# A change to a kernel

A Trainium2 kernel in raw Bass. Each change is traced through the code before it is run; then its result is given, and at the end why.

## The inputs

From the reference program:

~~~python
kernel_name = 'mk_decoder_postln_d1_seqx_r8_95b9ea'
~~~

The reference program's inputs, by name, type and shape:

~~~text
x: float32 [16, 56, 256]
ctx_2048: float32 [16, 1500, 256]
mask_BxS2_ik0: int32 [16, 1500]
L0_attn_Wq: float32 [256, 256]
L0_attn_bq: float32 [256]
L0_attn_Wk: float32 [256, 128]
L0_attn_bk: float32 [128]
L0_attn_Wv: float32 [256, 128]
L0_attn_bv: float32 [128]
L0_attn_Wo: float32 [256, 256]
L0_attn_bo: float32 [256]
L0_attn_Wr: float32 [256, 16]
L0_attn_br: float32 [16]
L0_xattn_Wq: float32 [256, 256]
L0_xattn_bq: float32 [256]
L0_xattn_Wk: float32 [256, 256]
L0_xattn_bk: float32 [256]
L0_xattn_Wv: float32 [256, 256]
L0_xattn_bv: float32 [256]
L0_xattn_Wo: float32 [256, 256]
L0_xattn_bo: float32 [256]
L0_xattn_ln_gamma: float32 [256]
L0_xattn_ln_beta: float32 [256]
L0_xattn_residual_scale: float32 []
L0_ffn_weight_up: float32 [1024, 256]
L0_ffn_weight_down: float32 [256, 1024]
L0_ffn_norm_weight: float32 [256]
L0_ffn_gamma: float32 [256]
~~~

## The kernel

This version passes the check below. Parts that the changes do not touch are left out, as marked.

~~~python
from contextlib import ExitStack
import numpy as np
import concourse.bass as bass
from concourse import mybir
F32 = mybir.dt.float32
F32R = mybir.dt.float32r
BF16 = mybir.dt.bfloat16
I32 = mybir.dt.int32
ALU = mybir.AluOpType
ACT = mybir.ActivationFunctionType
AX = mybir.AxisListType
B, SEQ, D = 16, 56, 256
CTX = 1500
NH, HD = 16, 16
NKV = 8
HID = 1024
TOPK = SEQ // 2
TILES = B // 2
SLOT = 64
KD = D // 128
CT = 125
NT = CTX // CT
NCH = 3
CH = CTX // NCH
TPC = NT // NCH
QUAD = 4 * SEQ
HQ = 2 * QUAD
SCALE = float(HD) ** -0.5
CLIP = 50.0
EXP_MAX = float(np.exp(np.float64(CLIP)))
EXP_MIN = float(np.exp(np.float64(-CLIP)))
NEG = -1e30
MAGIC = 1.5 * 2.0 ** 23
QB = 127.0
R_BQK, R_BO1, R_BO2, R_LNG, R_LNB, R_NW, R_FG = 0, 384, 640, 896, 1152, 1408, 1664
R_ALL = 1920
C_BV1, C_BQ2, C_BK2, C_BV2, C_BR, C_RS = 0, 2, 6, 8, 10, 11
C_ALL = 12
K_ID, K_D8, K_D4, K_DJ, K_DH, K_COS, K_SIN = 0, 128, 136, 140, 142, 158, 174
K_ALL = 190
LAG = 4
def spread(ap, axis, n):
    ap = ap.unsqueeze(axis)
    shape = list(ap.shape)
    shape[axis] = n
    return ap.to_broadcast(shape)
def build(nc, x, xT, ctxT, mask, w_qk, w_v, w_r, w_o, w_q2, w_k2, w_v2, w_o2, w_up, w_down,
          rows, cols, consts, out):
    with ExitStack() as ctx:
        def sb(name, shape, dt=F32):
            return ctx.enter_context(nc.sbuf_tensor(name, shape, dt))
        def sem(name):
            return ctx.enter_context(nc.semaphore(name))
        SC = ctx.enter_context(nc.psum_tensor("SC", [128, 2, 2, 512], F32))
        ACC = ctx.enter_context(nc.psum_tensor("ACC", [128, 2, 512], F32))
        W0 = ctx.enter_context(nc.psum_tensor("W0", [128, 512], F32))
        W1 = ctx.enter_context(nc.psum_tensor("W1", [128, 512], F32))
        W = [W0, W1]
        kc = sb("kc", [128, K_ALL])
        ident = kc[:, K_ID:K_ID + 128]
        d8 = kc[:, K_D8:K_D8 + 8]
        d4 = kc[:, K_D4:K_D4 + 4]
        dj = kc[:, K_DJ:K_DJ + 2]
        dh = kc[:, K_DH:K_DH + 16]
        rc = sb("rc", [128, R_ALL])
        cc = sb("cc", [128, C_ALL])
        ident_b = sb("ident_b", [128, 128], BF16)
        ones = sb("ones", [128, 64])
        ones_b = sb("ones_b", [64, 64], BF16)
        half = sb("half", [128, 1])
        mark = sb("mark", [1, 2])
        pbuf = sb("pbuf", [128, 4 * 2 * HQ])
        wqk, wv, wr, wo, wq2 = (
            pbuf[:, KD * o:KD * (o + n)].rearrange("p (k n) -> p k n", k=KD)
            for o, n in ((0, 384), (384, 128), (512, 32), (544, D), (800, 512)))
# ... lines 76 to 86 left out
        nbr = sb("nbr", [128, 1])
# ... lines 88 to 90 left out
        x1_all = sb("x1_all", [128, TILES, D])
        q2_all = sb("q2_all", [128, TILES, 4, 128])
# ... lines 93 to 96 left out
        kst = [sb(f"kst{i}", [128, 4, CTX], F32R) for i in range(2)]
# ... lines 98 to 103 left out
        raw = [v2[i][:, :, :].rearrange("p a n -> p (a n)") for i in range(2)]
        at = [0]
        def cut(n):
            i, o = at[0] // (NT * D), at[0] % (NT * D)
            if o + n > NT * D:
                i, o = i + 1, 0
            at[0] = i * NT * D + o + n
            return raw[i][:, o:o + n]
        xTt = cut(KD * 128).rearrange("p (k n) -> p k n", k=KD)
        xt = cut(D)
        xb = cut(D)
        qk = cut(384)
        rcos = cut(384)
        qkr = cut(384)
        er = cut(64)
        sg = [cut(SEQ + 4) for _ in range(3)]
        m8 = cut(8)
        qT = cut(256).rearrange("p (j n) -> p j n", j=2)
        pe = cut(2 * NKV * SLOT)
        pe4 = pe.rearrange("p (g j k) -> p g j k", g=NKV, j=2)[:, :, :, 0:SEQ]
        pe3 = pe.rearrange("p (h k) -> p h k", k=SLOT)[:, :, 0:SEQ]
        st_max = cut(16)
        st_sum = cut(16)
        st_rec = cut(16)
        oT = cut(256).rearrange("p (j n) -> p j n", j=2)
        y1 = cut(D)
        stats = cut(6)
        aggr = cut(2)
        veps = cut(1)
        rstd = cut(1)
        x1T = cut(256).rearrange("p (j n) -> p j n", j=2)
# ... lines 135 to 148 left out
        kbd = sb("kbd", [128, 2, NKV * SEQ])
        pT = sb("pT", [128, NKV, 128])
        vbd = sb("vbd", [128, 2, NKV, 32])
        negm = sb("negm", [64, SEQ], BF16)
        drop = sb("drop", [64, NH, SEQ], BF16)
# ... lines 154 to 167 left out
        x_in = sem("x_in")
        xT_in = sem("xT_in")
# ... lines 170 to 182 left out
        qk_ready = sem("qk_ready")
        rv_ready = sem("rv_ready")
        qk_biased = sem("qk_biased")
        er_ready = sem("er_ready")
        vbd_ready = sem("vbd_ready")
        rope_cos = sem("rope_cos")
        rope_sin = sem("rope_sin")
        roped = sem("roped")
        qT_ready = sem("qT_ready")
        kT_ready = sem("kT_ready")
        qT_copied = sem("qT_copied")
        kbd_ready = sem("kbd_ready")
        sig_plus = sem("sig_plus")
        sig_ready = sem("sig_ready")
        top8 = sem("top8")
        top8_out = sem("top8_out")
        negm_ready = sem("negm_ready")
        drop_ready = sem("drop_ready")
        s1_ready = sem("s1_ready")
        s1_max = sem("s1_max")
        s1_sub = sem("s1_sub")
        p1_exp = sem("p1_exp")
        p1_sum = sem("p1_sum")
        p1_rec = sem("p1_rec")
        p1_norm = sem("p1_norm")
        pT_ready = sem("pT_ready")
        pT_copied = sem("pT_copied")
        oT_ready = sem("oT_ready")
        oT_copied = sem("oT_copied")
        o1_ready = sem("o1_ready")
        xb_ready = sem("xb_ready")
        y1_ready = sem("y1_ready")
        y1_stats = sem("y1_stats")
        y1_aggr = sem("y1_aggr")
        y1_veps = sem("y1_veps")
        y1_rstd = sem("y1_rstd")
        x1_ready = sem("x1_ready")
        x1T_ready = sem("x1T_ready")
        x1T_copied = sem("x1T_copied")
        q2_ready = sem("q2_ready")
        q2_copied = sem("q2_copied")
# ... lines 224 to 263 left out
        def _(sp):
# ... lines 265 to 282 left out
            def load_context(b, c, slot):
                sp.dma_start(craw[:, slot, :, :],
                             ctxT[bass.ds(b, 1), :, c * CH:(c + 1) * CH].rearrange(
                                 "o (k p) n -> p (o k) n", p=128)).then_inc(c_in[c], 16)
# ... lines 287 to 290 left out
            sp.dma_start(xTt, xT[:, 0:128].rearrange("(k p) n -> p k n", p=128)).then_inc(xT_in, 16)
            sp.dma_start(xt, x[0, :, :]).then_inc(x_in, 16)
            with sp.Fori(1, TILES) as t:
                sp.wait_ge(rv_ready, t)
                sp.dma_start(xTt, xT[:, bass.ds(t * 128, 128)].rearrange(
                    "(k p) n -> p k n", p=128)).then_inc(xT_in, 16)
                sp.wait_ge(xb_ready, t)
                sp.dma_start(xt, x[bass.ds(t, 1), :, :].rearrange("o p n -> p (o n)")).then_inc(x_in, 16)
            def next_chunks(b, par, first=0):
                for c in range(first, NCH):
                    sp.wait_ge(clo_ready, b * NCH + (c - 1))
                    load_context(b, c, (par * NCH + c) % 2)
# ... lines 303 to 314 left out
        def _(te):
            te.wait_ge(set_ones, 3)
            te.wait_ge(wq_abs, 2)
            te.matmul(W0[0:64, 0:2], ones[:, :], wsum[:, :], start=True, stop=True).then_inc(den_ready, 1)
            te.matmul(W0[64:128, 0:2], ones[:, :], wsum[:, :], start=True, stop=True).then_inc(wq_sum, 1)
            te.wait_ge(wq_mean, 1)
            def stage1(t):
                te.wait_ge(xT_in, t * 16 + 16)
                for k in range(KD):
                    mm = te.matmul(W0[:, 0:384], xTt[:, k, :], wqk[:, k, :], start=k == 0, stop=k == KD - 1)
                mm.then_inc(qk_ready, 1)
                for b in range(2):
                    for k in range(KD):
                        te.matmul(W1[32 * b:32 * b + 32, 0:SLOT], wr[:, k, :],
                                  xTt[:, k, SLOT * b:SLOT * b + SLOT], start=k == 0, stop=k == KD - 1)
                for b in range(2):
                    for k in range(KD):
                        for j in range(2):
                            mm = te.matmul(W1[SLOT * j:SLOT * j + SLOT, 128 + 128 * b:256 + 128 * b],
                                           xTt[:, k, SLOT * b:SLOT * b + SLOT],
                                           wv[:, k, :], start=k == 0, stop=k == KD - 1)
                mm.then_inc(rv_ready, 1)
                te.wait_ge(roped, t + 1)
                for j in range(2):
                    mm = te.transpose(W0[:, 128 * j:128 * j + 128], qkr[:, 128 * j:128 * j + 128], ident)
                mm.then_inc(qT_ready, 1)
                te.wait_ge(er_ready, t + 1)
                te.wait_ge(vbd_ready, t * 2 + 2)
                te.transpose(W1[:, 0:128], qkr[:, 256:384], ident).then_inc(kT_ready, 1)
                te.wait_ge(qT_copied, t + 1)
                te.wait_ge(kbd_ready, t * 2 + 2)
                te.wait_ge(drop_ready, t + 1)
                for j in range(2):
                    for b in range(2):
                        o = W[j][SLOT * b:SLOT * b + SLOT, 0:NKV * SEQ]
                        te.matmul(o, qT[:, j, SLOT * b:SLOT * b + SLOT], kbd[:, b, :], start=True, stop=False)
                        mm = te.matmul(o, ones_b[32 * b:32 * b + 32, :],
                                       drop[32 * b:32 * b + 32, NKV * j:NKV * j + NKV, :],
                                       start=False, stop=True)
                    mm.then_inc(s1_ready, 1)
                te.wait_ge(s1_sub, t * 2 + 2)
                te.wait_ge(p1_norm, t + 1)
                for g in range(NKV):
                    mm = te.transpose(W[g // 4][:, 128 * (g % 4):128 * (g % 4) + 128],
                                      pe[:, 128 * g:128 * g + 128], ident)
                    if g % 4 == 3:
                        mm.then_inc(pT_ready, 1)
                te.wait_ge(pT_copied, t * 2 + 2)
                for g in range(NKV):
                    for b in range(2):
                        c = 128 * (g // 4) + SLOT * b
                        mm = te.matmul(W0[32 * (g % 4):32 * (g % 4) + 32, c:c + SLOT], vbd[:, b, g, :],
                                       pT[:, g, SLOT * b:SLOT * b + SLOT], start=True, stop=True)
                mm.then_inc(oT_ready, 1)
                te.wait_ge(oT_copied, t * 2 + 2)
                for k in range(KD):
                    mm = te.matmul(W1[:, 0:D], oT[:, k, :], wo[:, k, :], start=k == 0, stop=k == KD - 1)
                mm.then_inc(o1_ready, 1)
                te.wait_ge(x1_ready, t * 2 + 2)
                for j in range(KD):
                    mm = te.transpose(W0[:, 128 * j:128 * j + 128], y1[:, 128 * j:128 * j + 128], ident)
                mm.then_inc(x1T_ready, 1)
                te.wait_ge(x1T_copied, t + 1)
                for q in range(4):
                    for k in range(KD):
                        mm = te.matmul(W1[:, 128 * q:128 * q + 128], wq2[:, k, 128 * q:128 * q + 128],
                                       x1T[:, k, :], start=k == 0, stop=k == KD - 1)
                mm.then_inc(q2_ready, 1)
                te.wait_ge(q2_copied, t * 4 + 4)
            te.wait_ge(wself_in, 96)
            te.wait_ge(const_in, 64)
            with te.Fori(0, TILES) as t:
                stage1(t)
# ... lines 388 to 514 left out
        def _(se):
            def stage1(t):
                se.wait_ge(rv_ready, t + 1)
                se.activation(er[0:64, :], W1[0:64, 0:SLOT], ACT.Exp, bias=nbr[0:64, :], scale=-1.0)\
                  .then_inc(er_ready, 1)
                se.wait_ge(qT_ready, t + 1)
                se.copy(qT.rearrange("p j n -> p (j n)"), W0[:, 0:256]).then_inc(qT_copied, 1)
                se.wait_ge(s1_sub, t * 2 + 2)
                se.activation(pe3, pe3, ACT.Exp, scale=SCALE).then_inc(p1_exp, 1)
                se.wait_ge(pT_ready, t * 2 + 2)
                se.copy(pT[:, 0:4, :].rearrange("p g n -> p (g n)"), W0[:, :]).then_inc(pT_copied, 1)
                se.wait_ge(oT_ready, t + 1)
                for j in range(2):
                    se.activation(oT[:, j, :], W0[:, 128 * j:128 * j + 128], ACT.Identity,
                                  bias=cc[:, C_BV1 + j:C_BV1 + j + 1]).then_inc(oT_copied, 1)
                se.wait_ge(x1T_ready, t + 1)
                se.copy(x1T.rearrange("p j n -> p (j n)"), W0[:, 0:256]).then_inc(x1T_copied, 1)
                se.wait_ge(q2_ready, t + 1)
                for q in range(4):
                    se.activation(q2_all[:, bass.ds(t, 1), q, :].rearrange("p o n -> p (o n)"),
                                  W1[:, 128 * q:128 * q + 128], ACT.Identity,
                                  bias=cc[:, C_BQ2 + q:C_BQ2 + q + 1]).then_inc(q2_copied, 1)
            se.wait_ge(set_cols, 2)
            with se.Fori(0, TILES) as t:
                stage1(t)
# ... lines 540 to 602 left out
        def _(ge):
            ge.memset(ones[:, :], 1.0).then_inc(set_ones, 1)
            ge.memset(ones_b[:, :], 1.0).then_inc(set_ones, 1)
            ge.memset(half[:, :], -0.5).then_inc(set_ones, 1)
            ge.wait_ge(set_ones, 3)
            with ge.Fori(0, TILES) as t:
                ge.wait_ge(negm_ready, t + 1)
                ge.tensor_tensor(drop[:, :, :], spread(negm[:, :], 1, NH), spread(dh[0:64, :], 2, SEQ),
                                 ALU.mult).then_inc(drop_ready, 1)
                ge.wait_ge(y1_veps, t + 1)
                ge.tensor_tensor(rstd, veps, half[:, :], ALU.pow).then_inc(y1_rstd, 1)
            def split_low(m, par, c):
                ge.wait_ge(chi_ready, m * NCH + (c + 1))
                ge.tensor_tensor(clo[:, c, :, :], craw[:, (par * NCH + c) % 2, :, :], chi[:, c, :, :].bitcast(F32), ALU.subtract)\
                  .then_inc(clo_ready, 1)
# ... lines 618 to 648 left out
        def _(ve):
# ... lines 650 to 682 left out
            def wait_apart(semaphore, value):
                ve.wait_ge(semaphore, value)
                ve.tensor_copy(mark[:, 1:2], mark[:, 0:1])
            def stage1(t):
                ve.wait_ge(qk_ready, t + 1)
                ve.tensor_tensor(qk, W0[:, 0:384], rc[:, R_BQK:R_BQK + 384], ALU.add).then_inc(qk_biased, 1)
                ve.wait_ge(qk_biased, t + 1)
                heads = "p (h d) -> p h d"
                q3, c3, r3 = (a.rearrange(heads, d=HD) for a in (qk, rcos, qkr))
                cos = kc[:, K_COS:K_COS + HD]
                ve.tensor_tensor(c3, q3, spread(cos, 1, 24), ALU.mult).then_inc(rope_cos, 1)
                for h in range(2):
                    o, i = (slice(0, 8), slice(8, 16))[::1 - 2 * h]
                    ve.tensor_tensor(r3[:, :, o], q3[:, :, i],
                                     spread(kc[:, K_SIN + o.start:K_SIN + o.stop], 1, 24), ALU.mult)\
                      .then_inc(rope_sin, 1)
                ve.wait_ge(rope_cos, t + 1)
                ve.wait_ge(rope_sin, t * 2 + 2)
                ve.tensor_tensor(qkr, qkr, rcos, ALU.add).then_inc(roped, 1)
                ve.wait_ge(er_ready, t + 1)
                for b in range(2):
                    ve.tensor_tensor(
                        vbd[:, b, :, :].rearrange("p g (j d) -> p g j d", j=2),
                        spread(W1[:, 128 + 128 * b:256 + 128 * b].rearrange(
                            "p (g d) -> p g d", d=HD), 2, 2),
                        spread(spread(dj, 2, HD), 1, NKV), ALU.mult).then_inc(vbd_ready, 1)
                ve.tensor_scalar(er[0:64, :], er[0:64, :], 1.0, None, ALU.add).then_inc(sig_plus, 1)
                ve.wait_ge(sig_plus, t + 1)
                ve.reciprocal(sg[0][0:64, 0:SEQ], er[0:64, 0:SEQ]).then_inc(sig_ready, 1)
                wait_apart(sig_ready, t + 1)
                cur = 0
                for r in range(4):
                    nxt = 1 + r % 2
                    ve.max(m8[0:64, :], sg[cur][0:64, :]).then_inc(top8, 1)
                    wait_apart(top8, t * 4 + (r + 1))
                    ve.match_replace(sg[nxt][0:64, :], m8[0:64, :], sg[cur][0:64, :], -1.0)\
                      .then_inc(top8_out, 1)
                    wait_apart(top8_out, t * 4 + (r + 1))
                    cur = nxt
                ve.tensor_scalar(negm[:, :], sg[cur][0:64, 0:SEQ], 0.0, NEG, ALU.is_ge, ALU.mult)\
                  .then_inc(negm_ready, 1)
                ve.wait_ge(x_in, t * 16 + 16)
                ve.tensor_tensor(xb, xt, rc[:, R_BO1:R_BO1 + D], ALU.add).then_inc(xb_ready, 1)
                ve.wait_ge(kT_ready, t + 1)
                for b in range(2):
                    ve.tensor_tensor(kbd[:, b, :].rearrange("p (g k) -> p g k", g=NKV),
                                     spread(W1[:, SLOT * b:SLOT * b + SEQ], 1, NKV),
                                     spread(d8, 2, SEQ), ALU.mult).then_inc(kbd_ready, 1)
                for j in range(2):
                    ve.wait_ge(s1_ready, t * 2 + (j + 1))
                    s3 = W[j][:, 0:NKV * SEQ].rearrange("p (g k) -> p g k", g=NKV)
                    ve.tensor_reduce(st_max[:, 8 * j:8 * j + 8], s3, AX.X, ALU.max).then_inc(s1_max, 1)
                    ve.wait_ge(s1_max, t * 2 + (j + 1))
                    ve.tensor_tensor(pe4[:, :, j, :], s3, spread(st_max[:, 8 * j:8 * j + 8], 2, SEQ),
                                     ALU.subtract).then_inc(s1_sub, 1)
                ve.wait_ge(p1_exp, t + 1)
                ve.tensor_reduce(st_sum, pe3, AX.X, ALU.add).then_inc(p1_sum, 1)
                ve.wait_ge(p1_sum, t + 1)
                ve.reciprocal(st_rec, st_sum).then_inc(p1_rec, 1)
                ve.wait_ge(p1_rec, t + 1)
                ve.tensor_tensor(pe3, pe3, spread(st_rec, 2, SEQ), ALU.mult).then_inc(p1_norm, 1)
                ve.wait_ge(pT_ready, t * 2 + 2)
                ve.tensor_copy(pT[:, 4:8, :].rearrange("p g n -> p (g n)"), W1[:, :])\
                  .then_inc(pT_copied, 1)
                ve.wait_ge(o1_ready, t + 1)
                ve.tensor_tensor(y1, W1[:, 0:D], xb, ALU.add).then_inc(y1_ready, 1)
                ve.wait_ge(y1_ready, t + 1)
                ve.bn_stats(stats, y1).then_inc(y1_stats, 1)
                wait_apart(y1_stats, t + 1)
                ve.bn_aggr(aggr, stats).then_inc(y1_aggr, 1)
                ve.wait_ge(y1_aggr, t + 1)
                ve.tensor_scalar(veps, aggr[:, 1:2], 1e-5, None, ALU.add).then_inc(y1_veps, 1)
                ve.wait_ge(y1_rstd, t + 1)
                ve.tensor_scalar(y1, y1, aggr[:, 0:1], rstd, ALU.subtract, ALU.mult).then_inc(x1_ready, 1)
                ve.wait_ge(x1_ready, t * 2 + 1)
                ve.tensor_copy(x1_all[:, bass.ds(t, 1), :].rearrange("p o n -> p (o n)"), y1)\
                  .then_inc(x1_ready, 1)
            ve.wait_ge(wq_done, 2)
            ve.memset(pe, 0.0)
            ve.memset(sg[0][0:64, SEQ:SEQ + 4], 2.0)
            with ve.Fori(0, TILES) as t:
                stage1(t)
            def split_high(m, par, c):
                ve.wait_ge(c_in[c], m * 16 + 16)
                ve.tensor_copy(chi[:, c, :, :], craw[:, (par * NCH + c) % 2, :, :]).then_inc(chi_ready, 1)
# ... lines 768 to 795 left out
            def only_own(o, src):
                return ve.tensor_tensor(o.rearrange(h4, a=2, h=4), src, spread(spread(d4, 2, SEQ), 1, 2), ALU.mult)
# ... lines 798 to 911 left out
def kernel(**inputs):
# ... lines 913 to 942 left out
    heads = np.concatenate([np.arange(j, NH, 2) for j in range(2)])
# ... lines 944 to 946 left out
    for b in range(2):
        r = slice(SLOT * b, SLOT * b + SEQ)
        consts[r, K_COS:K_COS + HD] = np.tile(np.cos(freqs), 2)
# ... lines 950 to 971 left out
    for name, v in arrays.items():
        v = np.ascontiguousarray(v)
        feeds[f"in_{name}"] = v
        args.append(nc.dram_tensor(f"in_{name}", v.shape, mybir.dt.from_np(v.dtype), kind="ExternalInput").ap())
    out = nc.dram_tensor("out", (B, SEQ, D), F32, kind="ExternalOutput").ap()
# ... lines 977 to 980 left out
~~~

## The check

Each version is built for the chip and then run in the instruction-level simulator with its race detector on. The run must end, and the outputs must be finite and agree with the reference within bounds. A version can fail by a data race, a semaphore race, a deadlock, NaN or inf, wrong values, a read of memory that it has not written, or a refusal by the build. The simulator fills memory that was never written with NaN and refuses most reads of bytes that still belong to an earlier tile. The race detector takes semaphore waits and drains, with what follows from them, as order. Queue order serves between TensorE's matmuls and transposes, except in the row-tile case below; on another engine it does not order a compute instruction's write after an earlier compute instruction's read, whatever the distance. It also counts as data races, when nothing orders them, two engines on one PSUM bank and 32-partition quadrant, reads included; two matmuls from different row tiles of one tiling mode into one bank and quadrant; and two Pool instructions in which different Q7 cores both read or both write the same 16 partitions, the cores being counted from each operand's start partition. A wait on an engine's compute instruction covers its earlier compute instructions. Most reads of SBUF or PSUM bytes last written under another tensor's name are refused, padding included.

## Change 1, to the kernel above

~~~diff
--- before.py
+++ after.py
@@ -94,6 +94,8 @@
         craw = sb("craw", [128, 2, KD, CH])
         chi = sb("chi", [128, NCH, KD, CH], F32R)
         clo = sb("clo", [128, NCH, KD, CH], F32R)
+        with ExitStack() as lent:
+            early = lent.enter_context(nc.sbuf_tensor("early", [128, 2 * 4 * CTX], F32))
         kst = [sb(f"kst{i}", [128, 4, CTX], F32R) for i in range(2)]
         v2 = [sb(f"v2_{i}", [128, NT, D]) for i in range(2)]
         p2 = [pbuf[0:CT, 2 * HQ * i:2 * HQ * i + 2 * HQ] for i in range(3)]
@@ -101,6 +103,9 @@
         qh = sb("qh", [128, 4, SEQ], F32R)
         ql = sb("ql", [128, 4, SEQ], F32R)
         qbd = [[sb(f"qbd{i}{k}", [128, 4, 4, SEQ], F32R) for k in range(2)] for i in range(2)]
+        kbd = sb("kbd", [128, 2, NKV * SEQ])
+        pT = sb("pT", [128, NKV, 128])
+        vbd = sb("vbd", [128, 2, NKV, 32])
         raw = [v2[i][:, :, :].rearrange("p a n -> p (a n)") for i in range(2)]
         at = [0]
         def cut(n):
@@ -109,29 +114,47 @@
                 i, o = i + 1, 0
             at[0] = i * NT * D + o + n
             return raw[i][:, o:o + n]
-        xTt = cut(KD * 128).rearrange("p (k n) -> p k n", k=KD)
-        xt = cut(D)
-        xb = cut(D)
-        qk = cut(384)
-        rcos = cut(384)
-        qkr = cut(384)
-        er = cut(64)
-        sg = [cut(SEQ + 4) for _ in range(3)]
-        m8 = cut(8)
-        qT = cut(256).rearrange("p (j n) -> p j n", j=2)
-        pe = cut(2 * NKV * SLOT)
-        pe4 = pe.rearrange("p (g j k) -> p g j k", g=NKV, j=2)[:, :, :, 0:SEQ]
-        pe3 = pe.rearrange("p (h k) -> p h k", k=SLOT)[:, :, 0:SEQ]
-        st_max = cut(16)
-        st_sum = cut(16)
-        st_rec = cut(16)
-        oT = cut(256).rearrange("p (j n) -> p j n", j=2)
-        y1 = cut(D)
-        stats = cut(6)
-        aggr = cut(2)
-        veps = cut(1)
-        rstd = cut(1)
-        x1T = cut(256).rearrange("p (j n) -> p j n", j=2)
+        early_at = [0]
+        def cut_early(n):
+            early_at[0] += n
+            assert early_at[0] <= 8 * CTX
+            return early[:, early_at[0] - n:early_at[0]]
+        class Tile:
+            pass
+        T1 = [Tile(), Tile()]
+        for u, cut1 in enumerate((cut, cut_early)):
+            m = T1[u]
+            m.W = (W0, W1) if u == 0 else (SC[:, 0, 0, :], SC[:, 0, 1, :])
+            m.xTt = cut1(KD * 128).rearrange("p (k n) -> p k n", k=KD)
+            m.xt = cut1(D)
+            m.xb = cut1(D)
+            m.qk = cut1(384)
+            m.rcos = cut1(384)
+            m.qkr = cut1(384)
+            m.er = cut1(64)
+            m.sg = [cut1(SEQ + 4) for _ in range(3)]
+            m.m8 = cut1(8)
+            m.qT = cut1(256).rearrange("p (j n) -> p j n", j=2)
+            m.pe = cut1(2 * NKV * SLOT)
+            m.pe4 = m.pe.rearrange("p (g j k) -> p g j k", g=NKV, j=2)[:, :, :, 0:SEQ]
+            m.pe3 = m.pe.rearrange("p (h k) -> p h k", k=SLOT)[:, :, 0:SEQ]
+            m.st_max = cut1(16)
+            m.st_sum = cut1(16)
+            m.st_rec = cut1(16)
+            m.oT = cut1(256).rearrange("p (j n) -> p j n", j=2)
+            m.y1 = cut1(D)
+            m.stats = cut1(6)
+            m.aggr = cut1(2)
+            m.veps = cut1(1)
+            m.rstd = cut1(1)
+            m.x1T = cut1(256).rearrange("p (j n) -> p j n", j=2)
+        T1[0].kbd, T1[0].pT, T1[0].vbd = kbd, pT, vbd
+        T1[1].kbd = cut_early(2 * NKV * SEQ).rearrange("p (b n) -> p b n", b=2)
+        T1[1].pT = cut_early(NKV * 128).rearrange("p (g n) -> p g n", g=NKV)
+        T1[1].vbd = cut_early(2 * NKV * 32).rearrange("p (b g n) -> p b g n", b=2, g=NKV)
+        for u in range(2):
+            T1[u].negm = sb(f"negm{u}", [64, SEQ], BF16)
+            T1[u].drop = cut_early(NH * SEQ // 2)[0:64, :].bitcast(BF16).rearrange("p (h k) -> p h k", h=NH)
         at[0] = 0
         oTb = cut(KD * 128).rearrange("p (j n) -> p j n", j=KD)
         x1c = cut(D)
@@ -146,11 +169,6 @@
         y3 = cut(D)
         stats3 = cut(6)
         small = cut(16)
-        kbd = sb("kbd", [128, 2, NKV * SEQ])
-        pT = sb("pT", [128, NKV, 128])
-        vbd = sb("vbd", [128, 2, NKV, 32])
-        negm = sb("negm", [64, SEQ], BF16)
-        drop = sb("drop", [64, NH, SEQ], BF16)
         hT_hi = kst[0][:, 0, 0:HID].rearrange("p (k n) -> p k n", k=8)
         hT_lo = kst[0][:, 1, 0:HID].rearrange("p (k n) -> p k n", k=8)
         up_raw, down_raw = (raw[i][:, 0:2 * HID] for i in range(2))
@@ -165,8 +183,8 @@
         wv_in = sem("wv_in")
         wup_in = sem("wup_in")
         wdn_in = sem("wdn_in")
-        x_in = sem("x_in")
-        xT_in = sem("xT_in")
+        x_in = [sem(f"x_in{u}") for u in range(2)]
+        xT_in = [sem(f"xT_in{u}") for u in range(2)]
         c_in = [sem(f"c_in{c}") for c in range(NCH)]
         y_out = sem("y_out")
         set_ones = sem("set_ones")
@@ -288,14 +306,19 @@
                 load_context(0, c, c)
             sp.wait_ge(wkv_split, 4)
             sp.wait_ge(wq_done, 2)
-            sp.dma_start(xTt, xT[:, 0:128].rearrange("(k p) n -> p k n", p=128)).then_inc(xT_in, 16)
-            sp.dma_start(xt, x[0, :, :]).then_inc(x_in, 16)
-            with sp.Fori(1, TILES) as t:
-                sp.wait_ge(rv_ready, t)
-                sp.dma_start(xTt, xT[:, bass.ds(t * 128, 128)].rearrange(
-                    "(k p) n -> p k n", p=128)).then_inc(xT_in, 16)
-                sp.wait_ge(xb_ready, t)
-                sp.dma_start(xt, x[bass.ds(t, 1), :, :].rearrange("o p n -> p (o n)")).then_inc(x_in, 16)
+            for u in range(2):
+                sp.dma_start(T1[u].xTt, xT[:, 128 * u:128 * u + 128].rearrange(
+                    "(k p) n -> p k n", p=128)).then_inc(xT_in[u], 16)
+                sp.dma_start(T1[u].xt, x[u, :, :]).then_inc(x_in[u], 16)
+            with sp.Fori(1, TILES // 2) as r:
+                for u in range(2):
+                    sp.wait_ge(rv_ready, r * 2 + (u - 1))
+                    sp.dma_start(T1[u].xTt, xT[:, bass.ds((r * 2 + u) * 128, 128)].rearrange(
+                        "(k p) n -> p k n", p=128)).then_inc(xT_in[u], 16)
+                for u in range(2):
+                    sp.wait_ge(xb_ready, r * 2 + (u - 1))
+                    sp.dma_start(T1[u].xt, x[bass.ds(r * 2 + u, 1), :, :].rearrange(
+                        "o p n -> p (o n)")).then_inc(x_in[u], 16)
             def next_chunks(b, par, first=0):
                 for c in range(first, NCH):
                     sp.wait_ge(clo_ready, b * NCH + (c - 1))
@@ -318,73 +341,85 @@
             te.matmul(W0[0:64, 0:2], ones[:, :], wsum[:, :], start=True, stop=True).then_inc(den_ready, 1)
             te.matmul(W0[64:128, 0:2], ones[:, :], wsum[:, :], start=True, stop=True).then_inc(wq_sum, 1)
             te.wait_ge(wq_mean, 1)
-            def stage1(t):
-                te.wait_ge(xT_in, t * 16 + 16)
-                for k in range(KD):
-                    mm = te.matmul(W0[:, 0:384], xTt[:, k, :], wqk[:, k, :], start=k == 0, stop=k == KD - 1)
-                mm.then_inc(qk_ready, 1)
-                for b in range(2):
+            def stage1(r, u, phase):
+                t, m = r * 2 + u, T1[u]
+                if phase == 0:
+                    te.wait_ge(xT_in[u], r * 16 + 16)
                     for k in range(KD):
-                        te.matmul(W1[32 * b:32 * b + 32, 0:SLOT], wr[:, k, :],
-                                  xTt[:, k, SLOT * b:SLOT * b + SLOT], start=k == 0, stop=k == KD - 1)
-                for b in range(2):
+                        mm = te.matmul(m.W[0][:, 0:384], m.xTt[:, k, :], wqk[:, k, :], start=k == 0, stop=k == KD - 1)
+                    mm.then_inc(qk_ready, 1)
+                    for b in range(2):
+                        for k in range(KD):
+                            te.matmul(m.W[1][32 * b:32 * b + 32, 0:SLOT], wr[:, k, :],
+                                      m.xTt[:, k, SLOT * b:SLOT * b + SLOT], start=k == 0, stop=k == KD - 1)
+                    for b in range(2):
+                        for k in range(KD):
+                            for j in range(2):
+                                mm = te.matmul(m.W[1][SLOT * j:SLOT * j + SLOT, 128 + 128 * b:256 + 128 * b],
+                                               m.xTt[:, k, SLOT * b:SLOT * b + SLOT],
+                                               wv[:, k, :], start=k == 0, stop=k == KD - 1)
+                    mm.then_inc(rv_ready, 1)
+                elif phase == 1:
+                    te.wait_ge(roped, t + 1)
+                    for j in range(2):
+                        mm = te.transpose(m.W[0][:, 128 * j:128 * j + 128], m.qkr[:, 128 * j:128 * j + 128], ident)
+                    mm.then_inc(qT_ready, 1)
+                    te.wait_ge(er_ready, t + 1)
+                    te.wait_ge(vbd_ready, t * 2 + 2)
+                    te.transpose(m.W[1][:, 0:128], m.qkr[:, 256:384], ident).then_inc(kT_ready, 1)
+                elif phase == 2:
+                    te.wait_ge(qT_copied, t + 1)
+                    te.wait_ge(kbd_ready, t * 2 + 2)
+                    te.wait_ge(drop_ready, t + 1)
+                    for j in range(2):
+                        for b in range(2):
+                            o = m.W[j][SLOT * b:SLOT * b + SLOT, 0:NKV * SEQ]
+                            te.matmul(o, m.qT[:, j, SLOT * b:SLOT * b + SLOT], m.kbd[:, b, :], start=True, stop=False)
+                            mm = te.matmul(o, ones_b[32 * b:32 * b + 32, :],
+                                           m.drop[32 * b:32 * b + 32, NKV * j:NKV * j + NKV, :],
+                                           start=False, stop=True)
+                        mm.then_inc(s1_ready, 1)
+                elif phase == 3:
+                    te.wait_ge(s1_sub, t * 2 + 2)
+                    te.wait_ge(p1_norm, t + 1)
+                    for g in range(NKV):
+                        mm = te.transpose(m.W[g // 4][:, 128 * (g % 4):128 * (g % 4) + 128],
+                                          m.pe[:, 128 * g:128 * g + 128], ident)
+                        if g % 4 == 3:
+                            mm.then_inc(pT_ready, 1)
+                elif phase == 4:
+                    te.wait_ge(pT_copied, t * 2 + 2)
+                    for g in range(NKV):
+                        for b in range(2):
+                            c = 128 * (g // 4) + SLOT * b
+                            mm = te.matmul(m.W[0][32 * (g % 4):32 * (g % 4) + 32, c:c + SLOT], m.vbd[:, b, g, :],
+                                           m.pT[:, g, SLOT * b:SLOT * b + SLOT], start=True, stop=True)
+                    mm.then_inc(oT_ready, 1)
+                elif phase == 5:
+                    te.wait_ge(oT_copied, t * 2 + 2)
                     for k in range(KD):
-                        for j in range(2):
-                            mm = te.matmul(W1[SLOT * j:SLOT * j + SLOT, 128 + 128 * b:256 + 128 * b],
-                                           xTt[:, k, SLOT * b:SLOT * b + SLOT],
-                                           wv[:, k, :], start=k == 0, stop=k == KD - 1)
-                mm.then_inc(rv_ready, 1)
-                te.wait_ge(roped, t + 1)
-                for j in range(2):
-                    mm = te.transpose(W0[:, 128 * j:128 * j + 128], qkr[:, 128 * j:128 * j + 128], ident)
-                mm.then_inc(qT_ready, 1)
-                te.wait_ge(er_ready, t + 1)
-                te.wait_ge(vbd_ready, t * 2 + 2)
-                te.transpose(W1[:, 0:128], qkr[:, 256:384], ident).then_inc(kT_ready, 1)
-                te.wait_ge(qT_copied, t + 1)
-                te.wait_ge(kbd_ready, t * 2 + 2)
-                te.wait_ge(drop_ready, t + 1)
-                for j in range(2):
-                    for b in range(2):
-                        o = W[j][SLOT * b:SLOT * b + SLOT, 0:NKV * SEQ]
-                        te.matmul(o, qT[:, j, SLOT * b:SLOT * b + SLOT], kbd[:, b, :], start=True, stop=False)
-                        mm = te.matmul(o, ones_b[32 * b:32 * b + 32, :],
-                                       drop[32 * b:32 * b + 32, NKV * j:NKV * j + NKV, :],
-                                       start=False, stop=True)
-                    mm.then_inc(s1_ready, 1)
-                te.wait_ge(s1_sub, t * 2 + 2)
-                te.wait_ge(p1_norm, t + 1)
-                for g in range(NKV):
-                    mm = te.transpose(W[g // 4][:, 128 * (g % 4):128 * (g % 4) + 128],
-                                      pe[:, 128 * g:128 * g + 128], ident)
-                    if g % 4 == 3:
-                        mm.then_inc(pT_ready, 1)
-                te.wait_ge(pT_copied, t * 2 + 2)
-                for g in range(NKV):
-                    for b in range(2):
-                        c = 128 * (g // 4) + SLOT * b
-                        mm = te.matmul(W0[32 * (g % 4):32 * (g % 4) + 32, c:c + SLOT], vbd[:, b, g, :],
-                                       pT[:, g, SLOT * b:SLOT * b + SLOT], start=True, stop=True)
-                mm.then_inc(oT_ready, 1)
-                te.wait_ge(oT_copied, t * 2 + 2)
-                for k in range(KD):
-                    mm = te.matmul(W1[:, 0:D], oT[:, k, :], wo[:, k, :], start=k == 0, stop=k == KD - 1)
-                mm.then_inc(o1_ready, 1)
-                te.wait_ge(x1_ready, t * 2 + 2)
-                for j in range(KD):
-                    mm = te.transpose(W0[:, 128 * j:128 * j + 128], y1[:, 128 * j:128 * j + 128], ident)
-                mm.then_inc(x1T_ready, 1)
-                te.wait_ge(x1T_copied, t + 1)
-                for q in range(4):
-                    for k in range(KD):
-                        mm = te.matmul(W1[:, 128 * q:128 * q + 128], wq2[:, k, 128 * q:128 * q + 128],
-                                       x1T[:, k, :], start=k == 0, stop=k == KD - 1)
-                mm.then_inc(q2_ready, 1)
-                te.wait_ge(q2_copied, t * 4 + 4)
+                        mm = te.matmul(m.W[1][:, 0:D], m.oT[:, k, :], wo[:, k, :], start=k == 0, stop=k == KD - 1)
+                    mm.then_inc(o1_ready, 1)
+                elif phase == 6:
+                    te.wait_ge(x1_ready, t * 2 + 2)
+                    for j in range(KD):
+                        mm = te.transpose(m.W[0][:, 128 * j:128 * j + 128], m.y1[:, 128 * j:128 * j + 128], ident)
+                    mm.then_inc(x1T_ready, 1)
+                elif phase == 7:
+                    te.wait_ge(x1T_copied, t + 1)
+                    for q in range(4):
+                        for k in range(KD):
+                            mm = te.matmul(m.W[1][:, 128 * q:128 * q + 128], wq2[:, k, 128 * q:128 * q + 128],
+                                           m.x1T[:, k, :], start=k == 0, stop=k == KD - 1)
+                    mm.then_inc(q2_ready, 1)
+                elif phase == 8:
+                    te.wait_ge(q2_copied, t * 4 + 4)
             te.wait_ge(wself_in, 96)
             te.wait_ge(const_in, 64)
-            with te.Fori(0, TILES) as t:
-                stage1(t)
+            with te.Fori(0, TILES // 2) as r:
+                for phase in range(9):
+                    for u in range(2):
+                        stage1(r, u, phase)
             three = ((0, 0), (0, 1), (1, 0))
             cparts = (chi, clo)
             def kv_piece(m, k, prev=False):
@@ -513,30 +548,40 @@
                 mm.then_inc(dn_ready, 1)
         @block.scalar
         def _(se):
-            def stage1(t):
-                se.wait_ge(rv_ready, t + 1)
-                se.activation(er[0:64, :], W1[0:64, 0:SLOT], ACT.Exp, bias=nbr[0:64, :], scale=-1.0)\
-                  .then_inc(er_ready, 1)
-                se.wait_ge(qT_ready, t + 1)
-                se.copy(qT.rearrange("p j n -> p (j n)"), W0[:, 0:256]).then_inc(qT_copied, 1)
-                se.wait_ge(s1_sub, t * 2 + 2)
-                se.activation(pe3, pe3, ACT.Exp, scale=SCALE).then_inc(p1_exp, 1)
-                se.wait_ge(pT_ready, t * 2 + 2)
-                se.copy(pT[:, 0:4, :].rearrange("p g n -> p (g n)"), W0[:, :]).then_inc(pT_copied, 1)
-                se.wait_ge(oT_ready, t + 1)
-                for j in range(2):
-                    se.activation(oT[:, j, :], W0[:, 128 * j:128 * j + 128], ACT.Identity,
-                                  bias=cc[:, C_BV1 + j:C_BV1 + j + 1]).then_inc(oT_copied, 1)
-                se.wait_ge(x1T_ready, t + 1)
-                se.copy(x1T.rearrange("p j n -> p (j n)"), W0[:, 0:256]).then_inc(x1T_copied, 1)
-                se.wait_ge(q2_ready, t + 1)
-                for q in range(4):
-                    se.activation(q2_all[:, bass.ds(t, 1), q, :].rearrange("p o n -> p (o n)"),
-                                  W1[:, 128 * q:128 * q + 128], ACT.Identity,
-                                  bias=cc[:, C_BQ2 + q:C_BQ2 + q + 1]).then_inc(q2_copied, 1)
+            def stage1(r, u, phase):
+                t, m = r * 2 + u, T1[u]
+                if phase == 0:
+                    se.wait_ge(rv_ready, t + 1)
+                    se.activation(m.er[0:64, :], m.W[1][0:64, 0:SLOT], ACT.Exp, bias=nbr[0:64, :], scale=-1.0)\
+                      .then_inc(er_ready, 1)
+                elif phase == 1:
+                    se.wait_ge(qT_ready, t + 1)
+                    se.copy(m.qT.rearrange("p j n -> p (j n)"), m.W[0][:, 0:256]).then_inc(qT_copied, 1)
+                elif phase == 2:
+                    se.wait_ge(s1_sub, t * 2 + 2)
+                    se.activation(m.pe3, m.pe3, ACT.Exp, scale=SCALE).then_inc(p1_exp, 1)
+                elif phase == 3:
+                    se.wait_ge(pT_ready, t * 2 + 2)
+                    se.copy(m.pT[:, 0:4, :].rearrange("p g n -> p (g n)"), m.W[0][:, :]).then_inc(pT_copied, 1)
+                elif phase == 4:
+                    se.wait_ge(oT_ready, t + 1)
+                    for j in range(2):
+                        se.activation(m.oT[:, j, :], m.W[0][:, 128 * j:128 * j + 128], ACT.Identity,
+                                      bias=cc[:, C_BV1 + j:C_BV1 + j + 1]).then_inc(oT_copied, 1)
+                elif phase == 5:
+                    se.wait_ge(x1T_ready, t + 1)
+                    se.copy(m.x1T.rearrange("p j n -> p (j n)"), m.W[0][:, 0:256]).then_inc(x1T_copied, 1)
+                elif phase == 6:
+                    se.wait_ge(q2_ready, t + 1)
+                    for q in range(4):
+                        se.activation(q2_all[:, bass.ds(t, 1), q, :].rearrange("p o n -> p (o n)"),
+                                      m.W[1][:, 128 * q:128 * q + 128], ACT.Identity,
+                                      bias=cc[:, C_BQ2 + q:C_BQ2 + q + 1]).then_inc(q2_copied, 1)
             se.wait_ge(set_cols, 2)
-            with se.Fori(0, TILES) as t:
-                stage1(t)
+            with se.Fori(0, TILES // 2) as r:
+                for phase in range(7):
+                    for u in range(2):
+                        stage1(r, u, phase)
             def evacuate(m, par, k, item0, item1):
                 c, r = k // TPC, k % TPC
                 if r < 2:
@@ -605,12 +650,14 @@
             ge.memset(ones_b[:, :], 1.0).then_inc(set_ones, 1)
             ge.memset(half[:, :], -0.5).then_inc(set_ones, 1)
             ge.wait_ge(set_ones, 3)
-            with ge.Fori(0, TILES) as t:
-                ge.wait_ge(negm_ready, t + 1)
-                ge.tensor_tensor(drop[:, :, :], spread(negm[:, :], 1, NH), spread(dh[0:64, :], 2, SEQ),
-                                 ALU.mult).then_inc(drop_ready, 1)
-                ge.wait_ge(y1_veps, t + 1)
-                ge.tensor_tensor(rstd, veps, half[:, :], ALU.pow).then_inc(y1_rstd, 1)
+            with ge.Fori(0, TILES // 2) as r:
+                for u in range(2):
+                    ge.wait_ge(negm_ready, r * 2 + (u + 1))
+                    ge.tensor_tensor(T1[u].drop, spread(T1[u].negm[:, :], 1, NH),
+                                     spread(dh[0:64, :], 2, SEQ), ALU.mult).then_inc(drop_ready, 1)
+                for u in range(2):
+                    ge.wait_ge(y1_veps, r * 2 + (u + 1))
+                    ge.tensor_tensor(T1[u].rstd, T1[u].veps, half[:, :], ALU.pow).then_inc(y1_rstd, 1)
             def split_low(m, par, c):
                 ge.wait_ge(chi_ready, m * NCH + (c + 1))
                 ge.tensor_tensor(clo[:, c, :, :], craw[:, (par * NCH + c) % 2, :, :], chi[:, c, :, :].bitcast(F32), ALU.subtract)\
@@ -683,85 +730,97 @@
             def wait_apart(semaphore, value):
                 ve.wait_ge(semaphore, value)
                 ve.tensor_copy(mark[:, 1:2], mark[:, 0:1])
-            def stage1(t):
-                ve.wait_ge(qk_ready, t + 1)
-                ve.tensor_tensor(qk, W0[:, 0:384], rc[:, R_BQK:R_BQK + 384], ALU.add).then_inc(qk_biased, 1)
-                ve.wait_ge(qk_biased, t + 1)
-                heads = "p (h d) -> p h d"
-                q3, c3, r3 = (a.rearrange(heads, d=HD) for a in (qk, rcos, qkr))
-                cos = kc[:, K_COS:K_COS + HD]
-                ve.tensor_tensor(c3, q3, spread(cos, 1, 24), ALU.mult).then_inc(rope_cos, 1)
-                for h in range(2):
-                    o, i = (slice(0, 8), slice(8, 16))[::1 - 2 * h]
-                    ve.tensor_tensor(r3[:, :, o], q3[:, :, i],
-                                     spread(kc[:, K_SIN + o.start:K_SIN + o.stop], 1, 24), ALU.mult)\
-                      .then_inc(rope_sin, 1)
-                ve.wait_ge(rope_cos, t + 1)
-                ve.wait_ge(rope_sin, t * 2 + 2)
-                ve.tensor_tensor(qkr, qkr, rcos, ALU.add).then_inc(roped, 1)
-                ve.wait_ge(er_ready, t + 1)
-                for b in range(2):
-                    ve.tensor_tensor(
-                        vbd[:, b, :, :].rearrange("p g (j d) -> p g j d", j=2),
-                        spread(W1[:, 128 + 128 * b:256 + 128 * b].rearrange(
-                            "p (g d) -> p g d", d=HD), 2, 2),
-                        spread(spread(dj, 2, HD), 1, NKV), ALU.mult).then_inc(vbd_ready, 1)
-                ve.tensor_scalar(er[0:64, :], er[0:64, :], 1.0, None, ALU.add).then_inc(sig_plus, 1)
-                ve.wait_ge(sig_plus, t + 1)
-                ve.reciprocal(sg[0][0:64, 0:SEQ], er[0:64, 0:SEQ]).then_inc(sig_ready, 1)
-                wait_apart(sig_ready, t + 1)
-                cur = 0
-                for r in range(4):
-                    nxt = 1 + r % 2
-                    ve.max(m8[0:64, :], sg[cur][0:64, :]).then_inc(top8, 1)
-                    wait_apart(top8, t * 4 + (r + 1))
-                    ve.match_replace(sg[nxt][0:64, :], m8[0:64, :], sg[cur][0:64, :], -1.0)\
-                      .then_inc(top8_out, 1)
-                    wait_apart(top8_out, t * 4 + (r + 1))
-                    cur = nxt
-                ve.tensor_scalar(negm[:, :], sg[cur][0:64, 0:SEQ], 0.0, NEG, ALU.is_ge, ALU.mult)\
-                  .then_inc(negm_ready, 1)
-                ve.wait_ge(x_in, t * 16 + 16)
-                ve.tensor_tensor(xb, xt, rc[:, R_BO1:R_BO1 + D], ALU.add).then_inc(xb_ready, 1)
-                ve.wait_ge(kT_ready, t + 1)
-                for b in range(2):
-                    ve.tensor_tensor(kbd[:, b, :].rearrange("p (g k) -> p g k", g=NKV),
-                                     spread(W1[:, SLOT * b:SLOT * b + SEQ], 1, NKV),
-                                     spread(d8, 2, SEQ), ALU.mult).then_inc(kbd_ready, 1)
-                for j in range(2):
-                    ve.wait_ge(s1_ready, t * 2 + (j + 1))
-                    s3 = W[j][:, 0:NKV * SEQ].rearrange("p (g k) -> p g k", g=NKV)
-                    ve.tensor_reduce(st_max[:, 8 * j:8 * j + 8], s3, AX.X, ALU.max).then_inc(s1_max, 1)
-                    ve.wait_ge(s1_max, t * 2 + (j + 1))
-                    ve.tensor_tensor(pe4[:, :, j, :], s3, spread(st_max[:, 8 * j:8 * j + 8], 2, SEQ),
-                                     ALU.subtract).then_inc(s1_sub, 1)
-                ve.wait_ge(p1_exp, t + 1)
-                ve.tensor_reduce(st_sum, pe3, AX.X, ALU.add).then_inc(p1_sum, 1)
-                ve.wait_ge(p1_sum, t + 1)
-                ve.reciprocal(st_rec, st_sum).then_inc(p1_rec, 1)
-                ve.wait_ge(p1_rec, t + 1)
-                ve.tensor_tensor(pe3, pe3, spread(st_rec, 2, SEQ), ALU.mult).then_inc(p1_norm, 1)
-                ve.wait_ge(pT_ready, t * 2 + 2)
-                ve.tensor_copy(pT[:, 4:8, :].rearrange("p g n -> p (g n)"), W1[:, :])\
-                  .then_inc(pT_copied, 1)
-                ve.wait_ge(o1_ready, t + 1)
-                ve.tensor_tensor(y1, W1[:, 0:D], xb, ALU.add).then_inc(y1_ready, 1)
-                ve.wait_ge(y1_ready, t + 1)
-                ve.bn_stats(stats, y1).then_inc(y1_stats, 1)
-                wait_apart(y1_stats, t + 1)
-                ve.bn_aggr(aggr, stats).then_inc(y1_aggr, 1)
-                ve.wait_ge(y1_aggr, t + 1)
-                ve.tensor_scalar(veps, aggr[:, 1:2], 1e-5, None, ALU.add).then_inc(y1_veps, 1)
-                ve.wait_ge(y1_rstd, t + 1)
-                ve.tensor_scalar(y1, y1, aggr[:, 0:1], rstd, ALU.subtract, ALU.mult).then_inc(x1_ready, 1)
-                ve.wait_ge(x1_ready, t * 2 + 1)
-                ve.tensor_copy(x1_all[:, bass.ds(t, 1), :].rearrange("p o n -> p (o n)"), y1)\
-                  .then_inc(x1_ready, 1)
+            def stage1(r, u, phase):
+                t, m = r * 2 + u, T1[u]
+                if phase == 0:
+                    ve.wait_ge(qk_ready, t + 1)
+                    ve.tensor_tensor(m.qk, m.W[0][:, 0:384], rc[:, R_BQK:R_BQK + 384], ALU.add).then_inc(qk_biased, 1)
+                    ve.wait_ge(qk_biased, t + 1)
+                    heads = "p (h d) -> p h d"
+                    q3, c3, r3 = (a.rearrange(heads, d=HD) for a in (m.qk, m.rcos, m.qkr))
+                    cos = kc[:, K_COS:K_COS + HD]
+                    ve.tensor_tensor(c3, q3, spread(cos, 1, 24), ALU.mult).then_inc(rope_cos, 1)
+                    for h in range(2):
+                        o, i = (slice(0, 8), slice(8, 16))[::1 - 2 * h]
+                        ve.tensor_tensor(r3[:, :, o], q3[:, :, i],
+                                         spread(kc[:, K_SIN + o.start:K_SIN + o.stop], 1, 24), ALU.mult)\
+                          .then_inc(rope_sin, 1)
+                    ve.wait_ge(rope_cos, t + 1)
+                    ve.wait_ge(rope_sin, t * 2 + 2)
+                    ve.tensor_tensor(m.qkr, m.qkr, m.rcos, ALU.add).then_inc(roped, 1)
+                    ve.wait_ge(er_ready, t + 1)
+                    for b in range(2):
+                        ve.tensor_tensor(
+                            m.vbd[:, b, :, :].rearrange("p g (j d) -> p g j d", j=2),
+                            spread(m.W[1][:, 128 + 128 * b:256 + 128 * b].rearrange(
+                                "p (g d) -> p g d", d=HD), 2, 2),
+                            spread(spread(dj, 2, HD), 1, NKV), ALU.mult).then_inc(vbd_ready, 1)
+                elif phase == 1:
+                    ve.tensor_scalar(m.er[0:64, :], m.er[0:64, :], 1.0, None, ALU.add).then_inc(sig_plus, 1)
+                    ve.wait_ge(sig_plus, t + 1)
+                    ve.reciprocal(m.sg[0][0:64, 0:SEQ], m.er[0:64, 0:SEQ]).then_inc(sig_ready, 1)
+                    wait_apart(sig_ready, t + 1)
+                    cur = 0
+                    for k in range(4):
+                        nxt = 1 + k % 2
+                        ve.max(m.m8[0:64, :], m.sg[cur][0:64, :]).then_inc(top8, 1)
+                        wait_apart(top8, t * 4 + (k + 1))
+                        ve.match_replace(m.sg[nxt][0:64, :], m.m8[0:64, :], m.sg[cur][0:64, :], -1.0)\
+                          .then_inc(top8_out, 1)
+                        wait_apart(top8_out, t * 4 + (k + 1))
+                        cur = nxt
+                    ve.tensor_scalar(m.negm[:, :], m.sg[cur][0:64, 0:SEQ], 0.0, NEG, ALU.is_ge, ALU.mult)\
+                      .then_inc(negm_ready, 1)
+                elif phase == 2:
+                    ve.wait_ge(x_in[u], r * 16 + 16)
+                    ve.tensor_tensor(m.xb, m.xt, rc[:, R_BO1:R_BO1 + D], ALU.add).then_inc(xb_ready, 1)
+                    ve.wait_ge(kT_ready, t + 1)
+                    for b in range(2):
+                        ve.tensor_tensor(m.kbd[:, b, :].rearrange("p (g k) -> p g k", g=NKV),
+                                         spread(m.W[1][:, SLOT * b:SLOT * b + SEQ], 1, NKV),
+                                         spread(d8, 2, SEQ), ALU.mult).then_inc(kbd_ready, 1)
+                elif phase == 3:
+                    for j in range(2):
+                        ve.wait_ge(s1_ready, t * 2 + (j + 1))
+                        s3 = m.W[j][:, 0:NKV * SEQ].rearrange("p (g k) -> p g k", g=NKV)
+                        ve.tensor_reduce(m.st_max[:, 8 * j:8 * j + 8], s3, AX.X, ALU.max).then_inc(s1_max, 1)
+                        ve.wait_ge(s1_max, t * 2 + (j + 1))
+                        ve.tensor_tensor(m.pe4[:, :, j, :], s3, spread(m.st_max[:, 8 * j:8 * j + 8], 2, SEQ),
+                                         ALU.subtract).then_inc(s1_sub, 1)
+                elif phase == 4:
+                    ve.wait_ge(p1_exp, t + 1)
+                    ve.tensor_reduce(m.st_sum, m.pe3, AX.X, ALU.add).then_inc(p1_sum, 1)
+                    ve.wait_ge(p1_sum, t + 1)
+                    ve.reciprocal(m.st_rec, m.st_sum).then_inc(p1_rec, 1)
+                    ve.wait_ge(p1_rec, t + 1)
+                    ve.tensor_tensor(m.pe3, m.pe3, spread(m.st_rec, 2, SEQ), ALU.mult).then_inc(p1_norm, 1)
+                elif phase == 5:
+                    ve.wait_ge(pT_ready, t * 2 + 2)
+                    ve.tensor_copy(m.pT[:, 4:8, :].rearrange("p g n -> p (g n)"), m.W[1][:, :])\
+                      .then_inc(pT_copied, 1)
+                elif phase == 6:
+                    ve.wait_ge(o1_ready, t + 1)
+                    ve.tensor_tensor(m.y1, m.W[1][:, 0:D], m.xb, ALU.add).then_inc(y1_ready, 1)
+                    ve.wait_ge(y1_ready, t + 1)
+                    ve.bn_stats(m.stats, m.y1).then_inc(y1_stats, 1)
+                    wait_apart(y1_stats, t + 1)
+                    ve.bn_aggr(m.aggr, m.stats).then_inc(y1_aggr, 1)
+                    ve.wait_ge(y1_aggr, t + 1)
+                    ve.tensor_scalar(m.veps, m.aggr[:, 1:2], 1e-5, None, ALU.add).then_inc(y1_veps, 1)
+                elif phase == 7:
+                    ve.wait_ge(y1_rstd, t + 1)
+                    ve.tensor_scalar(m.y1, m.y1, m.aggr[:, 0:1], m.rstd, ALU.subtract, ALU.mult).then_inc(x1_ready, 1)
+                    ve.wait_ge(x1_ready, t * 2 + 1)
+                    ve.tensor_copy(x1_all[:, bass.ds(t, 1), :].rearrange("p o n -> p (o n)"), m.y1)\
+                      .then_inc(x1_ready, 1)
             ve.wait_ge(wq_done, 2)
-            ve.memset(pe, 0.0)
-            ve.memset(sg[0][0:64, SEQ:SEQ + 4], 2.0)
-            with ve.Fori(0, TILES) as t:
-                stage1(t)
+            for m in T1:
+                ve.memset(m.pe, 0.0)
+                ve.memset(m.sg[0][0:64, SEQ:SEQ + 4], 2.0)
+            with ve.Fori(0, TILES // 2) as r:
+                for phase in range(8):
+                    for u in range(2):
+                        stage1(r, u, phase)
             def split_high(m, par, c):
                 ve.wait_ge(c_in[c], m * 16 + 16)
                 ve.tensor_copy(chi[:, c, :, :], craw[:, (par * NCH + c) % 2, :, :]).then_inc(chi_ready, 1)
~~~

### Trace

**1. Hunks in order.**
- Allocation: `early`, 12000 F32 per partition, comes from an inner ExitStack that closes before `kst` is made. `kbd`, `pT`, `vbd` move up.
- Scratch: `T1[0]` keeps W0/W1 and the `v2` cuts. `T1[1]` takes `SC[:, 0, 0, :]`, `SC[:, 0, 1, :]` and cuts of `early`. `negm` is doubled, and both `drop`s lie in `early`.
- Semaphores: `x_in` and `xT_in` are split by `u`; every other stage-1 semaphore stays single.
- SP: loads for two tiles per round.
- TensorE: nine phases, each run for u=0 then u=1, over four rounds.
- ScalarE: seven such phases. Pool: drop pair, then rstd pair. VectorE: eight phases.

**2. Do the cuts fit, and is the space there?** For u=1: xTt, xt, xb 768; qk, rcos, qkr 1152 (1920); er 64; sg 180; m8 8; qT 256 (2428); pe 1024 (3452); st 48; oT 256; y1 256 (4012); stats, aggr, veps, rstd 10; x1T 256 (4278). Then kbd 896, pT 1024, vbd 512 (6710), and two drops of 448 (7606). `assert early_at[0] <= 8 * CTX` allows 12000. `early` is 48000 bytes per partition, and the two `kst` tensors are 2*4*1500*4 = 48000, so they can take its place. The old `drop` goes and one `negm` is added, so the remaining space shrinks. `bitcast(BF16)` turns 448 F32 into 896 = 16*56.

**3. Is anything in `early` read unwritten?** `for m in T1: ve.memset(m.pe, 0.0)` covers the padding columns of `pe`, and the `sg[0]` tail gets 2.0. `kbd`, `vbd`, `pT` and `drop` are fully written before use. Writes and reads both go through `early`. Whether the setup or later stages touch `kst` or `SC` in conflict lies in omitted lines. The printed end of stage 1 is `te.wait_ge(q2_copied, t * 4 + 4)`, which stands before later TensorE work.

**4. SP counts.** At r=1, u=0 waits for `rv_ready` 1 and u=1 for 2; at r=3 they wait for 5 and 6. The previous tile in slot u is 2r-2+u, whose count is 2r-1+u, as coded. `xb_ready` is the same. Each `x_in[u]`/`xT_in[u]` has one transfer in flight, and consumers wait for `r * 16 + 16`: 16, 32, up to 64. These agree.

**5. Can the phases deadlock?** TensorE phase 0 fills both tiles with no inner dependency. VectorE phase 0 u=0 needs `qk_ready` 1 and `er_ready` 1, and ScalarE phase 0 supplies the latter. TensorE phase 1 needs `roped` and `vbd_ready`, both from VectorE phase 0. VectorE phase 2 needs `kT_ready` from TensorE phase 1. TensorE phase 2 needs drops, which need `negm` from VectorE phase 1. Scores, exp, norm, transposes, PV, output projection, and rstd follow in the same order on all queues. Pool issues both drops before either rstd, and VectorE issues both negm before either veps. No cycle appears.

**6. PSUM banks.** u=0 and u=1 use different banks, so overlapping phases do not collide across tiles. Within a tile, `roped` closes the read of `W[0][:, 0:384]`; `er_ready` and `vbd_ready` close those of `W[1]`; `s1_sub` closes the score reads. GpSimd touches no PSUM. ScalarE and VectorE access SC as they did W. TensorE phase 4 and 5 depend on `pT_copied`, taken next.

**7. Which semaphores have two incrementing engines?** Interleaving two tiles matters wherever a single count is fed from two queues. `qk_ready`, `rv_ready`, `pT_ready` and `s1_ready` are TensorE only; `er_ready`, `oT_copied`, `q2_copied` are ScalarE only; `vbd_ready`, `kbd_ready`, `x1_ready`, `s1_sub` are VectorE only; `drop_ready` and `y1_rstd` are Pool only. Each of those rises in tile order. `pT_copied` has two sources:
- ScalarE phase 3: `se.copy(m.pT[:, 0:4, :]..., m.W[0][:, :]).then_inc(pT_copied, 1)`
- VectorE phase 5: `ve.tensor_copy(m.pT[:, 4:8, :]..., m.W[1][:, :]).then_inc(pT_copied, 1)`

The consumer is TensorE phase 4: `te.wait_ge(pT_copied, t * 2 + 2)`.

**8. Trace `pT_copied` in round 0.** TensorE phase 3 finishes u=0 (`pT_ready` 2) and then u=1 (`pT_ready` 4) before any phase 4. ScalarE phase 3 u=0 waits for 2, copies, +1; u=1 waits for 4, copies, +1. VectorE phase 5 does the same on its own queue. TensorE phase 4 u=0 waits for 2. The intended pair is ScalarE u=0 with VectorE u=0. Can ScalarE u=0 and ScalarE u=1 make 2 alone?

ScalarE u=1 needs `pT_ready` 4, which needs `p1_norm` 2, from VectorE phase 4 u=1. VectorE's phase 5 u=0 copy comes after that in its queue, and nothing makes ScalarE's second copy or TensorE's u=1 transposes wait for it. So 2 can be reached with VectorE's u=0 copy unfinished. The mirror case exists too: VectorE's two copies can make 2 before ScalarE's u=0 copy ends.

In the earlier code tile t+1's transposes came after tile t's `pT_copied` wait, so only the two intended increments could meet it. That protection has gone.

**9. What follows.** Phase 4 u=0 reads `m.pT[:, g, ...]` for g=4..7, which VectorE may still be writing. In the mirror case phase 4 writes `m.W[0]` under ScalarE's read. These are data races in consequence. The u=1 wait for 4 needs all four increments and is sound; round 1 repeats the fault at 6, and round 3 (u=0, t=6) at 14.

By likely timing VectorE starts its u=0 copy as the u=1 transposes start, so values may well come out right. The wait remains ambiguous on the ordering graph.

**10. Remaining places.** `y1_rstd` is waited on by VectorE at t+1, and Pool raises it in tile order. The two Pool rstd instructions use the same cores on the same partitions, since both start at partition 0. `negm` is rewritten a round later, after `y1_rstd`, whose Pool increment follows the drop reads. `x1_ready` is raised twice per tile in phase 7 by VectorE, and `t * 2 + 1` is met only by the intended first one. The new loop name `k` in the top-8 loop avoids shadowing `r`. All close.

**11. Weighing.** The one fault is the shared `pT_copied`: its u=0 wait can be met by different increments. The first complaint should be about that wait, a semaphore race; the unordered `pT[:, 4:8]` read and, in the mirror case, the `m.W[0]` overwrite are its consequences and the alternative report. Deadlock, space and unwritten reads are closed on the printed lines. The forecast is failure by a semaphore race.

Verdict before the run: it fails with a semaphore race (chance of passing: 5 in 100).

### Result

The version failed with a semaphore race.

~~~text
SemaphoreRace: DVE (I-3267) increments semaphore 151:pT_copied from 2 to 3 and is not ordered after PE (I-320)'s wait for it >= 2, which can be met by Activation (I-1943) (incremented it to 2) and also by this update: on hardware the wait may pass after either.
~~~

## Trying a fix

Steps 7 to 9 found this: Activation I-1943, ScalarE's u=1 copy, takes `pT_copied` to 2; DVE I-3267, VectorE's u=0 copy, takes it to 3, unordered after PE I-320's wait. Each `u` needs its own semaphore, so only its pair of copies counts.

~~~diff
--- before.py
+++ after.py
@@ -225,5 +225,5 @@
         p1_norm = sem("p1_norm")
         pT_ready = sem("pT_ready")
-        pT_copied = sem("pT_copied")
+        pT_copied = [sem(f"pT_copied{u}") for u in range(2)]
         oT_ready = sem("oT_ready")
         oT_copied = sem("oT_copied")
@@ -389,5 +389,5 @@
                             mm.then_inc(pT_ready, 1)
                 elif phase == 4:
-                    te.wait_ge(pT_copied, t * 2 + 2)
+                    te.wait_ge(pT_copied[u], r * 2 + 2)
                     for g in range(NKV):
                         for b in range(2):
@@ -563,5 +563,5 @@
                 elif phase == 3:
                     se.wait_ge(pT_ready, t * 2 + 2)
-                    se.copy(m.pT[:, 0:4, :].rearrange("p g n -> p (g n)"), m.W[0][:, :]).then_inc(pT_copied, 1)
+                    se.copy(m.pT[:, 0:4, :].rearrange("p g n -> p (g n)"), m.W[0][:, :]).then_inc(pT_copied[u], 1)
                 elif phase == 4:
                     se.wait_ge(oT_ready, t + 1)
@@ -798,5 +798,5 @@
                     ve.wait_ge(pT_ready, t * 2 + 2)
                     ve.tensor_copy(m.pT[:, 4:8, :].rearrange("p g n -> p (g n)"), m.W[1][:, :])\
-                      .then_inc(pT_copied, 1)
+                      .then_inc(pT_copied[u], 1)
                 elif phase == 6:
                     ve.wait_ge(o1_ready, t + 1)
~~~

Each semaphore gains two per round, one per engine, so `r * 2 + 2` is 2, 4, 6, 8 and needs both copies. The next increments follow the next round's transposes, which TensorE issues after the wait. The patch adds one semaphore. The other printed stage-1 counts each rise from one engine or one transfer in flight. The remaining risk is a hidden fault in the use of `early` or `SC` at left-out lines, which is likely small. Chance of passing: 84 in 100.

The patched version passed the check.

The run confirms that one semaphore per `u` clears the report and that nothing else is flagged; the patched version was not run on a chip. It cures the fault, adds no order beyond each tile's own two copies, and gives up no overlap. "ScalarE's u=1 copy, takes `pT_copied` to 2" is one reading: ScalarE's u=0 copy could make that 2 after VectorE's u=0 copy, with VectorE's u=1 copy next.

## Why change 1 failed

The rule that decides comes from the message: an update that can also meet a wait must be ordered after it. An update ordered after the increments that the wait counted is safe too. Before the change, tile t+1's transposes stood behind tile t's `pT_copied` wait in TensorE's queue, which held back both engines' next copies.

A chip is exposed as well: by the code, the wait can pass with half of `pT` uncopied, so phase 4 may read stale `pT` or overwrite `W[0]` under ScalarE's read, which the Trainium skill's PSUM page calls a collision. Whether timing would reach it is not run.

The trace in hindsight. Steps 7 and 8 decided the verdict, and they hold. Step 8 gave both ways to a count of 2 that leaves a copy of the first tile out. The message does not say which tile each copy belongs to, so it does not choose between them.

In step 2, "the remaining space shrinks" holds only for the space in use: `drop` gave back 16*56*2 = 1792 bytes per partition and the second `negm` takes 112, so the free space grows. The other counts hold: 7606 of 12000 F32 in `early`, 48000 bytes for both `kst`, waits of 6 in round 1 and 14 for t=6.

Step 3 left `kst` and `SC` use to omitted lines, and step 5 found no deadlock; the patched version, which keeps the layout and the phases, settles these for the simulator only.

To carry over. When a change interleaves two tiles, look for every semaphore raised from more than one queue and ask whether an increment for the second tile can stand in for a missing one of the first tile at the first tile's wait; if so, the sum no longer says which work is done.
